# A change to a kernel

A Trainium2 kernel in raw Bass. Each change is traced through the code before it is run; then its result is given, and at the end why.

## The inputs

From the reference program:

~~~python
kernel_name = 'mk_decoder_postln_d1_seqx_r8_61fc00'
~~~

The reference program's inputs, by name, type and shape:

~~~text
x: float32 [4, 256, 256]
ctx_1024: float32 [4, 256, 128]
L0_attn_weight_qkv: float32 [3072, 256]
L0_attn_weight_proj: float32 [256, 2048]
L0_xattn_in_proj_w: float32 [256, 128]
L0_xattn_conv_w: float32 [256, 1, 4]
L0_xattn_conv_b: float32 [256]
L0_xattn_x_proj_w: float32 [40, 256]
L0_xattn_dt_proj_w: float32 [256, 8]
L0_xattn_dt_proj_b: float32 [256]
L0_xattn_A_log: float32 [256, 16]
L0_xattn_D: float32 [256]
L0_ffn_W_up: float32 [256, 256]
L0_ffn_W_down: float32 [256, 256]
L0_ffn_W_gate: float32 [8, 256]
L0_ffn_W_expert: float32 [256, 256]
~~~

## The kernel

This version passes the check below. Parts that the changes do not touch are left out, as marked.

~~~python
from contextlib import ExitStack
import concourse.bass as bass
from concourse import mybir
ALU = mybir.AluOpType
ACT = mybir.ActivationFunctionType
AX = mybir.AxisListType
F32 = mybir.dt.float32
F16 = mybir.dt.float16
BF16 = mybir.dt.bfloat16
I32 = mybir.dt.int32
P = 128
B, S, HID = 4, 256, 256
NH, NKV, D = 16, 4, 128
QPG = NH // NKV
GW = (QPG + 2) * D
NG = B * NKV
T = B * S
KT = HID // P
DM, NS, DC, DTR = 128, 16, 4, 8
DT = 256 // P
NE = 8
# ... lines 22 to 27 stand in the diff
Y_OUT = 1.0 / 256.0
MASKED = -3.0e38
SMALL = 0.01
def batch_group(i):
    return (i // NKV, i % NKV) if isinstance(i, int) else ((i >> 2) & 3, i & 3)
def decoder_kernel(nc, xT, x, wqkvT, wpT, ctxT, inT, conv_w, conv_b, xprojT, dtT, dt_b, A_log, D_skip,
                   upT, downT, gateT, expert, out):
    bc_rows = nc.dram_tensor("bc_rows", (2 * NS, T), F32, kind="Internal").ap()
    with ExitStack() as ctx:
        def sb(name, shape, dt=F32):
            return ctx.enter_context(nc.sbuf_tensor(name, shape, dt))
        def sem(name):
            return ctx.enter_context(nc.semaphore(name))
        xT_f = sb("xT_f", [P, KT, T])
        xT_hi = sb("xT_hi", [P, KT, T], F16)
# ... lines 43 to 49 left out
        resid = sb("resid", [P, B * KT, HID])
# ... lines 51 to 62 left out
        ident = sb("ident", [P, P])
# ... lines 64 to 68 left out
        cb = sb("cb", [P, DT])
        xp_w = sb("xp_w", [P, DT, DTR + 2 * NS])
        dt_w = sb("dt_w", [DTR, 2 * P])
        dtb = sb("dtb", [P, DT])
        a_mat = sb("a_mat", [P, DT, NS])
        d_col = sb("d_col", [P, DT])
        u = sb("u", [P, DT, T])
        dt = sb("dt", [P, DT, T])
        du = sb("du", [P, DT, T])
        y_acc = sb("y_acc", [P, DT, T])
        decay = sb("decay", [P, DT, T])
        drive = sb("drive", [P, DT, T])
        h_st = sb("h_st", [P, DT, B * (S + DC - 1)])
        b_row = sb("b_row", [P, T])
        c_row = sb("c_row", [P, 2, T])
# ... lines 84 to 96 stand in the diff
        top_s = sb("top_s", [P, 2 * B, 1])
        top_r = sb("top_r", [P, 2 * B, 1])
        rw = sb("rw", [P, 2 * B, 2])
        rw_sum = sb("rw_sum", [P, 2 * B, 1])
        ctx_sb = du[:, 0, :]
        x_pad = h_st[:].rearrange("p j (b l) -> p j b l", b=B)
        wq_flat = wqkv_f[:].rearrange("p k n -> p (k n)")
        z_silu = wq_flat[:, 0:2048].rearrange("p (t n) -> p t n", n=HID)
        gated = wq_flat[:, 2048:4096].rearrange("p (t n) -> p t n", n=HID)
        x2T = wq_flat[:, 4096:6144].rearrange("p (k t) -> p k t", k=KT)
        wp_flat = wp_f[:].rearrange("p h n -> p (h n)")
# ... lines 108 to 114 stand in the diff
        ps_pt = [bank[5], bank[6]]
        x_loaded, x_rest_loaded = sem("x_loaded"), sem("x_rest_loaded")
        wq0_loaded, wq1_loaded, wq_loaded = sem("wq0_loaded"), sem("wq1_loaded"), sem("wq_loaded")
        wp0_loaded, wp_loaded = sem("wp0_loaded"), sem("wp_loaded")
        ctx_loaded, cw_loaded, scanw_loaded, late_loaded = sem("ctx_loaded"), sem("cw_loaded"), sem("scanw_loaded"), sem("late_loaded")
        bc_stored, b_loaded, c_loaded, out_stored = sem("bc_stored"), sem("b_loaded"), sem("c_loaded"), sem("out_stored")
        pad_zeroed, consts, consts_b = sem("pad_zeroed"), sem("consts"), sem("consts_b")
        x_hi_done, x_lo_done, x_rest_lo = sem("x_hi_done"), sem("x_lo_done"), sem("x_rest_lo")
        wq_hi_done, wq_lo_done = sem("wq_hi_done"), sem("wq_lo_done")
        wp_hi_done, wp_lo_done = sem("wp_hi_done"), sem("wp_lo_done")
        in_done, pad_done, conv0_done, conv1_done, u_done = (sem("in_done"), sem("pad_done"), sem("conv0_done"),
                                                             sem("conv1_done"), sem("u_done"))
        xp_done, xdbl_done, dtp_done, dt_out = sem("xp_done"), sem("xdbl_done"), sem("dtp_done"), sem("dt_out")
        sp_exp, sp_ln, series0, a_exp, a_done = sem("sp_exp"), sem("sp_ln"), sem("series0"), sem("a_exp"), sem("a_done")
        series1, dt_log, dt_ready, du_done = sem("series1"), sem("dt_log"), sem("dt_ready"), sem("du_done")
        qk_ready, v_ready, qk_hi, qkv_out = sem("qk_ready"), sem("v_ready"), sem("qk_hi"), sem("qkv_out")
        scores_ready, max_done, exp_done = sem("scores_ready"), sem("max_done"), sem("exp_done")
        rsum_ready, probs_ready = sem("rsum_ready"), sem("probs_ready")
# ... lines 133 to 145 stand in the diff
            return bank[3 + unit if isinstance(i, int) and i == 0 else 3]
        block = ctx.enter_context(nc.Block())
        def loop(engine, start, end):
            return nc.Fori(start, end, engines=[engine], hint_back_edge=True)
        @block.sync
        def _(sp):
            xT_v = xT.rearrange("(k p) t -> p k t", p=P)
            wq_v = wqkvT.rearrange("(k p) n -> p k n", p=P)
            wp_v = wpT.rearrange("(h p) n -> p h n", p=P)
            sp.dma_start(ctx_sb, ctxT).then_inc(ctx_loaded, 16)
            sp.dma_start(in_w[:], inT).then_inc(ctx_loaded, 16)
            sp.dma_start(xT_f[:, :, 0:S], xT_v[:, :, 0:S]).then_inc(x_loaded, 16)
            sp.dma_start(wqkv_f[:, :, 0:GW], wq_v[:, :, 0:GW]).then_inc(wq0_loaded, 16)
            sp.dma_start(cw[:], conv_w.rearrange("(j p) k -> p j k", p=P)).then_inc(cw_loaded, 16)
            sp.dma_start(wqkv_f[:, :, GW:2 * GW], wq_v[:, :, GW:2 * GW]).then_inc(wq1_loaded, 16)
            sp.dma_start(wp_f[:, 0:QPG, :], wp_v[:, 0:QPG, :]).then_inc(wp0_loaded, 16)
            with nc.allow_non_contiguous_dma(reason="three short columns"):
                sp.dma_start(cb[:], conv_b.rearrange("(j p) -> p j", p=P)).then_inc(scanw_loaded, 16)
                sp.dma_start(dtb[:], dt_b.rearrange("(j p) -> p j", p=P)).then_inc(scanw_loaded, 16)
                sp.dma_start(d_col[:], D_skip.rearrange("(j p) -> p j", p=P)).then_inc(scanw_loaded, 16)
            sp.dma_start(xp_w[:], xprojT.rearrange("(j p) n -> p j n", p=P)).then_inc(scanw_loaded, 16)
            sp.dma_start(dt_w[:], dtT).then_inc(scanw_loaded, 16)
            sp.dma_start(a_mat[:], A_log.rearrange("(j p) n -> p j n", p=P)).then_inc(scanw_loaded, 16)
            sp.dma_start(wqkv_f[:, :, 2 * GW:], wq_v[:, :, 2 * GW:]).then_inc(wq_loaded, 16)
            sp.dma_start(wp_f[:, QPG:, :], wp_v[:, QPG:, :]).then_inc(wp_loaded, 16)
            sp.dma_start(xT_f[:, :, S:], xT_v[:, :, S:]).then_inc(x_rest_loaded, 16)
# ... lines 172 to 179 stand in the diff
            sp.dma_start(b_row[:], bc_rows[0:1, :].broadcast_to((P, T))).then_inc(b_loaded, 16)
            sp.dma_start(c_row[:, 0, :], bc_rows[NS:NS + 1, :].broadcast_to((P, T))).then_inc(c_loaded, 16)
            sp.wait_ge(c_loaded, 16)
            sp.dma_start(c_row[:, 1, :], bc_rows[NS + 1:NS + 2, :].broadcast_to((P, T))).then_inc(c_loaded, 16)
            with sp.Fori(1, NS - 2, 2) as n:
                for m in range(2):
                    sp.wait_ge(drive_ready, 2 * n + 2 * m)
                    sp.dma_start(b_row[:], bc_rows[bass.ds(n + m, 1), :].broadcast_to((P, T))).then_inc(b_loaded, 16)
                    sp.wait_ge(c_loaded, 16 * n + 16 * (m + 1))
                    sp.wait_ge(hc_ready, 2 * n + 2 * m)
                    sp.dma_start(c_row[:, m, :], bc_rows[bass.ds(n + (NS + 1 + m), 1), :].broadcast_to((P, T))
                                 ).then_inc(c_loaded, 16)
            sp.wait_ge(drive_ready, 2 * NS - 2)
            sp.dma_start(b_row[:], bc_rows[NS - 1:NS, :].broadcast_to((P, T))).then_inc(b_loaded, 16)
            out_v = out.rearrange("b (a p) n -> b p a n", p=P)
            for b in range(B):
                sp.wait_ge(y_ready, 2 * b + 2)
                sp.dma_start(out_v[b], res3[:, 2 * b:2 * b + 2, :]).then_inc(out_stored, 16)
            sp.wait_ge(out_stored, 16 * B)
        @block.tensor
        def _(pe):
            def products(o, lhs, rhs, start=True, stop=True, skip=False):
                n = len(lhs)
                for k in range(n):
                    (lh, ll), (rh, rl) = lhs[k], rhs[k]
# ... lines 205 to 208 left out
            def wq(g, off):
                return [(wqkv_hi[:, k, bass.ds(g * GW + off, D)], wqkv_lo[:, k, bass.ds(g * GW + off, D)]) for k in range(KT)]
            def xt(at, n):
                return [(xT_hi[:, k, bass.ds(at, n)], xT_lo[:, k, bass.ds(at, n)]) for k in range(KT)]
# ... lines 213 to 217 left out
            def k_unit(i):
                b, g = batch_group(i)
                products(ps_qkv(i, 2)[:, 0:S], wq(g, QPG * D), xt(b * S, S)).then_inc(qk_ready, 1)
# ... lines 221 to 296 left out
            def step(i, last=False, at=lambda place: None):
                transposes(i, 0)
                pe.wait_ge(qkv_out, 4 * i + 4)
                transposes(i, 1)
                at("q01")
                if not last:
                    q_unit(i + 1, 0)
                pv(i, 0)
                pv(i, 1)
                at("pv1")
                transposes(i, 2)
                transposes(i, 3)
                if not last:
                    pe.wait_ge(qkv_out, 4 * i + 5)
                    at("q23")
                    q_unit(i + 1, 1)
                at("pr01")
                project(i, 0)
                at("k")
                if not last:
                    pe.wait_ge(qkv_out, 4 * i + 6)
                    k_unit(i + 1)
                pv(i, 2)
                pv(i, 3)
                at("pv3")
                if not last:
                    pe.wait_ge(qkv_out, 4 * i + 7)
                    pe.wait_ge(exp_done, 4 * i + 4)
                    scores(i + 1)
                    at("v")
                    v_unit(i + 1)
                at("pr23")
                project(i, 1)
                at("end")
            def in_step0(place):
                if place == "q01":
                    pe.wait_ge(wq_lo_done, 2)
                elif place == "pr01":
                    pe.wait_ge(wp_lo_done, 1)
                elif place == "v":
                    pe.wait_ge(pt_out, QPG)
# ... lines 338 to 341 left out
                elif place == "end":
                    pe.wait_ge(xdbl_done, 2)
            def in_step1(place):
                if place == "q01":
                    pe.wait_ge(wq_lo_done, 3)
                elif place == "pr01":
                    pe.wait_ge(wp_lo_done, 2)
                elif place == "k":
# ... lines 350 to 410 stand in the diff
                act.wait_ge(in_done, 2 * j + c + 1)
                act.activation(x_pad[:, j, 2 * c:2 * c + 2, DC - 1:],
                               bank[4 + 2 * j + c][:].rearrange("p (b l) -> p b l", b=2), ACT.Copy).then_inc(pad_done, 1)
            def wq_high(g):
                w = slice(g * GW, (g + 1) * GW)
                act.activation(wqkv_hi[:, :, w], wqkv_f[:, :, w], ACT.Copy, scale=W_SCALE).then_inc(wq_hi_done, 1)
            act.wait_ge(x_loaded, 16)
            act.activation(xT_hi[:, :, 0:S], xT_f[:, :, 0:S], ACT.Copy).then_inc(x_hi_done, 1)
# ... lines 419 to 426 left out
            def qk_high(i, unit):
                act.wait_ge(qk_ready, 3 * i + unit + 1)
                o, n = ((q_hi[:, 0:512], 512), (q_hi[:, 512:1024], 512), (k_hi[:], 256))[unit]
                act.activation(o, ps_qkv(i, unit)[:, 0:n], ACT.Copy, scale=QK_OUT).then_inc(qk_hi, 1)
# ... lines 431 to 450 left out
            def scan_decay(n, j):
                act.wait_ge(scan_done, 2 * n + j + 1)
                act.activation(decay[:, j, :].rearrange("p (b l) -> p b l", b=B)[:, :, 1:],
                               dt[:, j, :].rearrange("p (b l) -> p b l", b=B)[:, :, 1:], ACT.Exp,
                               scale=a_mat[:, j, bass.ds(n, 1)]).then_inc(decay_ready, 1)
# ... lines 456 to 461 left out
            def step(i, slot, last=False):
                pt_copy(i, 0)
                pt_copy(i, 1)
                if not last:
                    qk_high(i + 1, 0)
                o_high(i, 0)
                pt_copy(i, 2)
                pt_copy(i, 3)
                if not last:
                    slot("q23")
                    qk_high(i + 1, 1)
                slot("k")
                if not last:
                    qk_high(i + 1, 2)
                slot("o")
                o_high(i, 1)
                if not last:
                    for h in range(QPG):
                        exps(i + 1, h)
                slot("end")
            def in_step0(slot):
                if slot == "k":
# ... lines 484 to 486 left out
                    act.activation(a_mat[:], a_mat[:], ACT.Exp).then_inc(a_exp, 1)
                if slot == "o":
                    act.wait_ge(conv0_done, DC)
                    act.activation(u[:, 0, :], decay[:, 0, :], ACT.Silu, bias=cb[:, 0:1]).then_inc(u_done, 1)
                    act.wait_ge(conv1_done, 2 * DC - 1)
                    act.activation(u[:, 1, :], decay[:, 1, :], ACT.Silu, bias=cb[:, 1:2]).then_inc(u_done, 1)
                if slot == "end":
                    for c in range(2):
                        act.wait_ge(xp_done, c + 1)
                        act.activation(xdbl[:, c * 512:(c + 1) * 512], bank[5 + c][0:DTR + 2 * NS, :],
                                       ACT.Copy).then_inc(xdbl_done, 1)
            def dt_copy(j, c):
                act.wait_ge(dtp_done, 2 * j + c + 1)
                w = slice(c * 512, (c + 1) * 512)
                act.activation(decay[:, j, w], bank[5 + c][:], ACT.Abs, bias=dtb[:, j:j + 1])
                act.activation(du[:, j, w], bank[5 + c][:], ACT.Relu, bias=dtb[:, j:j + 1]).then_inc(dt_out, 1)
            def soft_exp(j):
                act.wait_ge(dt_out, 2 * j + 2)
                act.activation(decay[:, j, :], decay[:, j, :], ACT.Exp, scale=-1.0).then_inc(sp_exp, 1)
            def soft_log(j):
                act.wait_ge(sp_exp, j + 1)
                act.activation(dt[:, j, :], decay[:, j, :], ACT.Ln, bias=1.0).then_inc(sp_ln, 1)
            def in_step1(slot):
                if slot == "k":
# ... lines 511 to 521 stand in the diff
                    soft_log(1)
                    act.preload_act_table(ACT.Exp)
            def in_step3(slot):
                if slot == "k":
                    act.wait_ge(a_done, 1)
                    act.wait_ge(dt_ready, 1)
                if slot == "o":
                    act.wait_ge(dt_ready, 2)
                scan_slots(0)(slot)
            def scan_slots(n):
                return lambda slot: scan_decay(n, "ko".index(slot)) if slot in "ko" else None
            step(0, in_step0)
            step(1, in_step1)
            step(2, in_step2)
            step(LAG, in_step3)
# ... lines 537 to 559 stand in the diff
            dve.tensor_tensor(xT_lo[:, :, 0:S], xT_f[:, :, 0:S], xT_hi[:, :, 0:S], ALU.subtract).then_inc(x_lo_done, 1)
            def wq_low(g):
                dve.wait_ge(wq_hi_done, g + 1)
                w = slice(g * GW, (g + 1) * GW)
                dve.scalar_tensor_tensor(out=wqkv_lo[:, :, w], in0=wqkv_f[:, :, w], scalar=W_SCALE, in1=wqkv_hi[:, :, w],
                                         op0=ALU.mult, op1=ALU.subtract).then_inc(wq_lo_done, 1)
            def wp_low(g):
                dve.wait_ge(wp_hi_done, g + 1)
                w = slice(g * QPG, (g + 1) * QPG)
                dve.scalar_tensor_tensor(out=wp_lo[:, w, :], in0=wp_f[:, w, :], scalar=W_SCALE, in1=wp_hi[:, w, :],
                                         op0=ALU.mult, op1=ALU.subtract).then_inc(wp_lo_done, 1)
            def conv_tap(k):
                acc = decay[:, 0, :].rearrange("p (b l) -> p b l", b=B)
                if k == 0:
# ... lines 574 to 576 left out
                    dve.tensor_scalar(acc, x_pad[:, 0, :, 0:S], cw[:, 0, 0:1], None, ALU.mult).then_inc(conv0_done, 1)
                else:
                    dve.wait_ge(conv0_done, k)
                    dve.scalar_tensor_tensor(out=acc, in0=x_pad[:, 0, :, k:k + S], scalar=cw[:, 0, k:k + 1], in1=acc,
                                             op0=ALU.mult, op1=ALU.add).then_inc(conv0_done, 1)
# ... lines 582 to 596 left out
            def normalise_probs(i, h):
                dve.wait_ge(exp_done, 4 * i + h + 1)
# ... lines 599 to 601 left out
                dve.tensor_scalar(e_sb[:, h, P:], e_sb[:, h, P:], rsum[:, h, 1:2], None, ALU.mult).then_inc(probs_ready, 1)
            def add_projection(i):
                dve.wait_ge(proj_done, 2 * i + 2)
                if not (isinstance(i, int) and i == 0):
                    dve.wait_ge(proj_added, i)
                r = resid[:, bass.ds(batch_group(i)[0] * 2, 2), :].rearrange("p a n -> p (a n)")
                dve.scalar_tensor_tensor(out=r, in0=ps_proj[:], scalar=Y_OUT, in1=r, op0=ALU.mult,
                                         op1=ALU.add).then_inc(proj_added, 1)
            def o_low(i, pair):
                dve.wait_ge(o_hi_done, 2 * i + pair + 1)
                dve.tensor_tensor(o_lo[:, 2 * pair:2 * pair + 2, :].rearrange("p h s -> p (h s)"), ps_o[:],
                                  o_hi[:, 2 * pair:2 * pair + 2, :].rearrange("p h s -> p (h s)"),
                                  ALU.subtract).then_inc(o_lo_done, 1)
            def scan(n, j):
# ... lines 616 to 622 stand in the diff
                dve.wait_ge(scan_done, 2 * n + j + 3)
                dve.wait_ge(c_loaded, 16 * n + 16)
                dve.tensor_tensor(h_st[:, j, 0:T], h_st[:, j, 0:T], c_row[:, bass.ds(n & 1, 1), :].rearrange("p a t -> p (a t)"),
                                  ALU.mult).then_inc(hc_ready, 1)
            conv_tap(0)
            wq_low(0)
# ... lines 629 to 637 left out
            def step(i, slot, last=False):
                normalise_probs(i, 2)
                normalise_probs(i, 3)
                slot(0)
                if not last:
                    qkv_low(i + 1, 0)
                if not (isinstance(i, int) and i == 0):
                    add_projection(i - 1)
                o_low(i, 0)
                slot(1)
                if not last:
                    qkv_low(i + 1, 1)
                slot(2)
                if not last:
                    qkv_low(i + 1, 2)
                slot(3)
                o_low(i, 1)
                if not last:
                    row_max(i + 1)
                    normalise_probs(i + 1, 0)
                    v_copy(i + 1)
                    normalise_probs(i + 1, 1)
# ... lines 660 to 690 left out
            def in_step1(slot):
                if slot == 0:
                    dve.wait_ge(late_loaded, 16 * 5)
# ... lines 694 to 698 left out
            def in_step2(slot):
                if slot == 0:
                    series_of_tile0()
                if slot == 3:
                    softplus(0)
            def in_step3(slot):
                if slot == 1:
                    softplus(1)
                scan_slots(0)(slot)
            def scan_slots(n):
                def slot(s):
                    if s >= 2 or not (isinstance(n, int) and n == 0):
                        (scan, times_c)[s % 2](*((n - 1, 1) if s < 2 else (n, 0)))
                return slot
            step(0, in_step0)
            step(1, in_step1)
            step(2, in_step2)
# ... lines 716 to 764 stand in the diff
                dve.wait_ge(route_exp, b + 1)
                dve.tensor_tensor(top_s[:, two, :], top_e[:, two, 0:1], top_e[:, two, 1:2], ALU.add).then_inc(route, 1)
                dve.wait_ge(route, n + 4)
                dve.reciprocal(top_r[:, two, :], top_s[:, two, :]).then_inc(route, 1)
                dve.wait_ge(route, n + 5)
                dve.tensor_tensor(rw[:, two, :], top_e[:, two, :], top_r[:, two, :].broadcast_to((P, 2, 2)),
# ... lines 771 to 788 stand in the diff
            pool.memset(mask_f[:], 0.0).then_inc(consts, 1)
            pool.memset(mhalf[:], -0.5)
            pool.memset(ident[:], 0.0).then_inc(consts, 1)
            pool.wait_ge(consts, 2)
            pool.affine_select(out=ident[:], in_=ident[:], compare_op=ALU.not_equal, fill=1.0, base=0, pattern=[[-1, P]],
# ... lines 794 to 797 left out
            pool.tensor_copy(ident_b[:], ident[:]).then_inc(consts_b, 1)
            pool.tensor_copy(mask_b[:], mask_f[:]).then_inc(consts_b, 1)
            def wq_high(g):
                w = slice(g * GW, (g + 1) * GW)
                pool.tensor_scalar(wqkv_hi[:, :, w], wqkv_f[:, :, w], W_SCALE, 1.0, ALU.mult, ALU.mult).then_inc(wq_hi_done, 1)
            def wp_high(g):
                w = slice(g * QPG, (g + 1) * QPG)
                pool.tensor_scalar(wp_hi[:, w, :], wp_f[:, w, :], W_SCALE, 1.0, ALU.mult, ALU.mult).then_inc(wp_hi_done, 1)
# ... lines 806 to 833 left out
            for j in range(DT):
                pool.wait_ge(u_done, j + 1)
                pool.tensor_scalar(y_acc[:, j, :], u[:, j, :], d_col[:, j:j + 1], 1.0, ALU.mult, ALU.mult).then_inc(acc_done, 1)
            def dt_u(j):
                pool.wait_ge(dt_ready, j + 1)
                pool.tensor_tensor(du[:, j, :], dt[:, j, :], u[:, j, :], ALU.mult).then_inc(du_done, 1)
            def drive_in(n, j):
                pool.wait_ge(b_loaded, 16 * n + 16)
                pool.wait_ge(scan_done, 2 * n + j + 1)
                pool.tensor_tensor(drive[:, j, :], du[:, j, :], b_row[:], ALU.mult).then_inc(drive_ready, 1)
            def accumulate(n, j):
                pool.wait_ge(hc_ready, 2 * n + j + 1)
                pool.wait_ge(acc_done, 2 * n + j + 1)
                pool.tensor_tensor(y_acc[:, j, :], y_acc[:, j, :], h_st[:, j, 0:T], ALU.add).then_inc(acc_done, 1)
            e, r = decay[:, 1, :], drive[:, 1, :]
            pool.wait_ge(sp_exp, 2)
            pool.tensor_scalar(r, e, 1.0 / 3.0, -0.5, ALU.mult, ALU.add).then_inc(series1, 1)
            pool.wait_ge(series1, 1)
            pool.tensor_tensor(r, r, e, ALU.mult).then_inc(series1, 1)
            pool.wait_ge(series1, 2)
            pool.tensor_scalar(r, r, 1.0, 1.0, ALU.mult, ALU.add).then_inc(series1, 1)
            pool.wait_ge(series1, 3)
            pool.tensor_tensor(r, r, e, ALU.mult).then_inc(series1, 1)
            for j in range(DT):
# ... lines 858 to 877 stand in the diff
    import numpy as np
    import concourse.bacc as bacc
    from concourse.bass_utils import run_bass_kernel_spmd
    x2 = np.asarray(x).reshape(B * S, HID)
    layout = {
        "xT": x2.T, "x": x2, "wqkvT": np.asarray(L0_attn_weight_qkv).T, "wpT": np.asarray(L0_attn_weight_proj).T,
        "ctxT": np.asarray(ctx_1024).reshape(B * S, DM).T, "inT": np.asarray(L0_xattn_in_proj_w).T,
# ... lines 885 to 887 left out
        "gateT": np.asarray(L0_ffn_W_gate).T, "expert": L0_ffn_W_expert,
# ... lines 889 to 899 left out
~~~

## The check

Each version is built for the chip and then run in the instruction-level simulator with its race detector on. The run must end, and the outputs must be finite and agree with the reference within bounds. A version can fail by a data race, a semaphore race, a deadlock, NaN or inf, wrong values, a read of memory that it has not written, or a refusal by the build. The simulator fills memory that was never written with NaN and refuses most reads of bytes that still belong to an earlier tile.

## Change 1, to the kernel above

~~~diff
--- before.py
+++ after.py
@@ -22,6 +22,8 @@
 EPS = 1e-5
 PE, ACTE, DVE, POOL = (mybir.EngineType.PE, mybir.EngineType.Activation, mybir.EngineType.DVE, mybir.EngineType.Pool)
 LAG = 3
+PE_TILE = DT * (NG - 1 - LAG) - 1
+TILES = DT * NS
 W_SCALE = 64.0
 QK_OUT = float(D) ** -0.25 / W_SCALE
 V_OUT = 1.0 / 16.0
@@ -84,13 +86,13 @@
         xdbl = sb("xdbl", [DTR + 2 * NS, T])
         up_w = sb("up_w", [P, KT, HID])
         down_w = sb("down_w", [P, KT, HID])
-        gate_w = sb("gate_w", [P, KT, NE])
-        exp_w = sb("exp_w", [P, KT, HID])
+        exp_w = sb("exp_w", [P, KT, HID + NE])
         stats = sb("stats", [P, 2 * B, 6])
         mv = sb("mv", [P, 2 * B, 2])
+        rstd = sb("rstd", [P, 2 * B])
         veps = sb("veps", [P, 2 * B])
-        rstd = sb("rstd", [P, 2 * B])
         mhalf = sb("mhalf", [P, 2 * B])
+        shift = sb("shift", [P, 2 * B])
         top = sb("top", [P, 2 * B, 8])
         top_d = sb("top_d", [P, 2 * B, 2])
         top_e = sb("top_e", [P, 2 * B, 2])
@@ -108,7 +110,9 @@
         hidden = wp_flat[:, 0:2048].rearrange("p (k t) -> p k t", k=KT)
         res3 = wp_flat[:, 2048:4096].rearrange("p (t n) -> p t n", n=HID)
         res2 = y_acc[:].rearrange("p j (t n) -> p (j t) n", n=HID)
-        bank = [ctx.enter_context(nc.psum_tensor(f"bank{n}", [P, 512], F32)) for n in range(8)]
+        y_ps = ctx.enter_context(nc.psum_tensor("y_ps", [P, 4, 512], F32))
+        bank = [y_ps[:, n, :] for n in range(4)]
+        bank += [ctx.enter_context(nc.psum_tensor(f"bank{n}", [P, 512], F32))[:] for n in range(4, 8)]
         ps_s0 = bank[0][:].rearrange("p (h t) -> p h t", h=QPG)
         ps_s1 = [bank[1 + n][:].rearrange("p (h t) -> p h t", h=2) for n in range(2)]
         ps_proj, ps_o = bank[4], bank[7]
@@ -133,13 +137,14 @@
         pt_ready, pt_out = sem("pt_ready"), sem("pt_out")
         pv_done, o_hi_done, o_lo_done = sem("pv_done"), sem("o_hi_done"), sem("o_lo_done")
         proj_done, proj_added = sem("proj_done"), sem("proj_added")
-        decay_ready, drive_ready, scan_done, hc_ready, acc_done = (sem("decay_ready"), sem("drive_ready"), sem("scan_done"),
-                                                                   sem("hc_ready"), sem("acc_done"))
-        st_done, mv_done, veps_done, rstd_done = sem("st_done"), sem("mv_done"), sem("veps_done"), sem("rstd_done")
+        decay_ready, drive_ready, scan_done, hc_ready, acc_done, ysum_done = (
+            sem("decay_ready"), sem("drive_ready"), sem("scan_done"), sem("hc_ready"), sem("acc_done"), sem("ysum_done"))
+        st_done, mv_done, veps_done = sem("st_done"), sem("mv_done"), sem("veps_done")
+        rstd_done, shift_done = sem("rstd_done"), sem("shift_done")
         x1_ready, z_ready, gated_ready, gT_ready, res2_ready = (sem("x1_ready"), sem("z_ready"), sem("gated_ready"),
                                                                 sem("gT_ready"), sem("res2_ready"))
         x2_ready, x2T_ps, x2T_ready = sem("x2_ready"), sem("x2T_ps"), sem("x2T_ready")
-        up_done, relu_done, gates_done, moe_done = sem("up_done"), sem("relu_done"), sem("gates_done"), sem("moe_done")
+        up_done, relu_done, expert_done, down_done = sem("up_done"), sem("relu_done"), sem("expert_done"), sem("down_done")
         route, route_exp, mix_done, res3_ready, y_ready = (sem("route"), sem("route_exp"), sem("mix_done"),
                                                            sem("res3_ready"), sem("y_ready"))
         def ps_qkv(i, unit):
@@ -172,8 +177,8 @@
             sp.dma_start(resid[:], x.rearrange("(t p) n -> p t n", p=P)).then_inc(late_loaded, 16)
             sp.dma_start(up_w[:], upT.rearrange("(k p) n -> p k n", p=P)).then_inc(late_loaded, 16)
             sp.dma_start(down_w[:], downT.rearrange("(k p) n -> p k n", p=P)).then_inc(late_loaded, 16)
-            sp.dma_start(gate_w[:], gateT.rearrange("(k p) n -> p k n", p=P)).then_inc(late_loaded, 16)
-            sp.dma_start(exp_w[:], expert.rearrange("(k p) n -> p k n", p=P)).then_inc(late_loaded, 16)
+            sp.dma_start(exp_w[:, :, HID:], gateT.rearrange("(k p) n -> p k n", p=P)).then_inc(late_loaded, 16)
+            sp.dma_start(exp_w[:, :, 0:HID], expert.rearrange("(k p) n -> p k n", p=P)).then_inc(late_loaded, 16)
             sp.wait_ge(xdbl_done, 2)
             sp.dma_start(bc_rows, xdbl[DTR:, :]).then_inc(bc_stored, 16)
             sp.wait_ge(bc_stored, 16)
@@ -350,61 +355,95 @@
                     pe.wait_ge(pt_out, 2 * QPG)
                     dt_proj(0, 0)
                     dt_proj(0, 1)
-                elif place == "v":
-                    pe.wait_ge(dt_out, 1)
+                elif place == "end":
+                    pe.wait_ge(dt_out, 2)
+                    pe.wait_ge(wq_lo_done, NKV)
+                    pe.wait_ge(wp_lo_done, NKV)
+                    pe.wait_ge(x_rest_lo, 2)
+            def in_step2(place):
+                if place == "k":
+                    pe.wait_ge(pt_out, 3 * QPG)
                     dt_proj(1, 0)
-                    pe.wait_ge(dt_out, 2)
                     dt_proj(1, 1)
                 elif place == "end":
                     pe.wait_ge(dt_out, 4)
-                    pe.wait_ge(wq_lo_done, NKV)
-                    pe.wait_ge(wp_lo_done, NKV)
-                    pe.wait_ge(x_rest_lo, 2)
+            def in_last_step(place):
+                if place == "k":
+                    add_tile(PE_TILE)
+                elif place == "pr23":
+                    add_tile(PE_TILE + 1)
             step(0, at=in_step0)
             step(1, at=in_step1)
-            with loop(PE, 2, NG - 1) as i:
+            step(2, at=in_step2)
+            with loop(PE, 3, NG - 1) as i:
                 step(i)
-            step(NG - 1, last=True)
+            def add_tile(m):
+                j = m % DT
+                if m < PE_TILE + DT:
+                    pe.wait_ge(exp_done, 4 * NG)
+                    pe.wait_ge(qkv_out, 4 * NG)
+                pe.wait_ge(hc_ready, m + 1)
+                for c in range(2):
+                    a = pe.matmul(y_ps[:, 2 * j + c, :], ident[:], h_st[:, j, c * 512:(c + 1) * 512],
+                                  start=m < PE_TILE + DT, stop=m >= TILES - DT)
+                a.then_inc(ysum_done, 1)
+            step(NG - 1, last=True, at=in_last_step)
+            pe.wait_ge(acc_done, DT + PE_TILE)
+            for j in range(DT):
+                for c in range(2):
+                    pe.matmul(y_ps[:, 2 * j + c, :], ident[:], y_acc[:, j, c * 512:(c + 1) * 512], start=False, stop=False)
+            for m in range(PE_TILE + 2, TILES):
+                add_tile(m)
             pe.wait_ge(late_loaded, 16 * 5)
+            pe.wait_ge(proj_added, NG)
             for b in range(B):
                 pe.wait_ge(gated_ready, b + 1)
                 for a in range(2):
                     for j in range(2):
-                        m = pe.transpose(bank[b][:, a * HID + j * P:a * HID + (j + 1) * P],
+                        m = pe.transpose(bank[4 + b][:, a * HID + j * P:a * HID + (j + 1) * P],
                                          gated[:, 2 * b + j, a * P:(a + 1) * P], ident[:])
                 m.then_inc(gT_ready, 1)
-            pe.wait_ge(proj_added, NG)
-            for b in range(B):
+            def x2_transposes(b):
                 pe.wait_ge(x2_ready, 2 * b + 2)
                 for k in range(KT):
                     for a in range(2):
-                        m = pe.transpose(bank[4 + b][:, k * S + a * P:k * S + (a + 1) * P],
+                        m = pe.transpose(bank[b][:, k * S + a * P:k * S + (a + 1) * P],
                                          res2[:, 2 * b + a, k * P:(k + 1) * P], ident[:])
                 m.then_inc(x2T_ps, 1)
-            for b in range(B):
+            def up(b):
                 pe.wait_ge(x2T_ready, b + 1)
                 for o in range(2):
                     for k in range(KT):
-                        m = pe.matmul(bank[b][:, o * S:(o + 1) * S], up_w[:, k, o * P:(o + 1) * P],
+                        m = pe.matmul(bank[4 + b][:, o * S:(o + 1) * S], up_w[:, k, o * P:(o + 1) * P],
                                       x2T[:, k, b * S:(b + 1) * S], start=k == 0, stop=k == KT - 1)
                 m.then_inc(up_done, 1)
-                for t in range(2 * b, 2 * b + 2):
+            def expert_and_down(b):
+                for t in (2 * b, 2 * b + 1):
+                    if t < 4:
+                        pe.wait_ge(x2T_ready, t + 1)
+                    else:
+                        pe.wait_ge(mix_done, 4 * ((t - 4) // 2) + t % 2 + 1)
                     for k in range(KT):
-                        m = pe.matmul(bank[4][:, t * NE:(t + 1) * NE], x2T[:, k, t * P:(t + 1) * P], gate_w[:, k, :],
+                        m = pe.matmul(bank[t % 4][:, 0:HID + NE], x2T[:, k, t * P:(t + 1) * P], exp_w[:, k, :],
                                       start=k == 0, stop=k == KT - 1)
-                m.then_inc(gates_done, 1)
-            for t in range(2 * B):
-                o = bank[(5, 6, 7, 0, 1, 2)[t % 6]]
-                pe.wait_ge(relu_done, t // 2 + 1 if t < 6 else B)
-                if t == 3:
-                    pe.wait_ge(relu_done, 3)
-                if t >= 6:
-                    pe.wait_ge(mix_done, 2 * (t - 5))
-                for k in range(KT):
-                    pe.matmul(o[:, 0:HID], hidden[:, k, t * P:(t + 1) * P], down_w[:, k, :], start=k == 0, stop=k == KT - 1)
-                for k in range(KT):
-                    m = pe.matmul(o[:, HID:], x2T[:, k, t * P:(t + 1) * P], exp_w[:, k, :], start=k == 0, stop=k == KT - 1)
-                m.then_inc(moe_done, 1)
+                    m.then_inc(expert_done, 1)
+                pe.wait_ge(relu_done, b + 1)
+                for t in (2 * b, 2 * b + 1):
+                    for k in range(KT):
+                        m = pe.matmul(bank[4 + b][:, (t % 2) * HID:(t % 2 + 1) * HID], hidden[:, k, t * P:(t + 1) * P],
+                                      down_w[:, k, :], start=k == 0, stop=k == KT - 1)
+                m.then_inc(down_done, 1)
+            x2_transposes(0)
+            x2_transposes(1)
+            up(0)
+            x2_transposes(2)
+            up(1)
+            x2_transposes(3)
+            up(2)
+            expert_and_down(0)
+            up(3)
+            for b in range(1, B):
+                expert_and_down(b)
         @block.scalar
         def _(act):
             def pad(j, c):
@@ -511,11 +550,10 @@
                     dt_copy(0, 0)
                     dt_copy(0, 1)
                     soft_exp(0)
-                if slot == "end":
+            def in_step2(slot):
+                if slot == "k":
                     dt_copy(1, 0)
                     dt_copy(1, 1)
-            def in_step2(slot):
-                if slot == "q23":
                     soft_exp(1)
                 if slot == "o":
                     soft_log(0)
@@ -537,23 +575,52 @@
             with loop(ACTE, LAG + 1, NG - 1) as i:
                 step(i, scan_slots(i - LAG))
             step(NG - 1, scan_slots(NG - 1 - LAG), last=True)
-            for n in range(NS - LAG, NS):
+            def x1(b):
+                act.wait_ge(shift_done, b + 1)
+                for t in (2 * b, 2 * b + 1):
+                    act.activation(resid[:, t, :], resid[:, t, :], ACT.Identity, bias=shift[:, t:t + 1],
+                                   scale=rstd[:, t:t + 1]).then_inc(x1_ready, 1)
+            for n in range(NG - LAG, NS):
                 for j in range(DT):
                     scan_decay(n, j)
+                if n == NG - LAG:
+                    x1(0)
+                    x1(1)
+                elif n == NS - 2:
+                    x1(2)
+                    x1(3)
             for b in range(B):
                 act.wait_ge(x1_ready, 2 * b + 2)
                 act.activation(z_silu[:, 2 * b:2 * b + 2, :], resid[:, 2 * b:2 * b + 2, :], ACT.Silu).then_inc(z_ready, 1)
-            for b in range(B):
+            act.preload_act_table(ACT.Exp)
+            def x2T_copy(b):
                 act.wait_ge(x2T_ps, b + 1)
-                act.activation(x2T[:, :, b * S:(b + 1) * S], bank[4 + b][:].rearrange("p (k s) -> p k s", k=KT),
+                act.activation(x2T[:, :, b * S:(b + 1) * S], bank[b].rearrange("p (k s) -> p k s", k=KT),
                                ACT.Copy).then_inc(x2T_ready, 1)
-            for b in range(B):
+            def relu(b):
                 act.wait_ge(up_done, b + 1)
-                act.activation(hidden[:, :, b * S:(b + 1) * S], bank[b][:].rearrange("p (k s) -> p k s", k=KT),
+                act.activation(hidden[:, :, b * S:(b + 1) * S], bank[4 + b].rearrange("p (k s) -> p k s", k=KT),
                                ACT.Relu).then_inc(relu_done, 1)
-            for b in range(B):
+            def route_exps(b):
                 act.wait_ge(route, 7 * b + 3)
                 act.activation(top_e[:, 2 * b:2 * b + 2, :], top_d[:, 2 * b:2 * b + 2, :], ACT.Exp).then_inc(route_exp, 1)
+            def last_norm(b):
+                act.wait_ge(shift_done, B + b + 1)
+                for t in (2 * b, 2 * b + 1):
+                    act.activation(res3[:, t, :], res3[:, t, :], ACT.Identity, bias=shift[:, t:t + 1],
+                                   scale=rstd[:, t:t + 1]).then_inc(y_ready, 1)
+            x2T_copy(0)
+            x2T_copy(1)
+            relu(0)
+            x2T_copy(2)
+            relu(1)
+            x2T_copy(3)
+            relu(2)
+            route_exps(0)
+            relu(3)
+            for b in range(1, B):
+                route_exps(b)
+                last_norm(b - 1)
         @block.vector
         def _(dve):
             dve.wait_ge(x_hi_done, 1)
@@ -616,7 +683,10 @@
                 m = 2 * n + j
                 dve.wait_ge(decay_ready, m + 1)
                 dve.wait_ge(drive_ready, m + 1)
-                dve.wait_ge(acc_done, m + 1)
+                if isinstance(m, int) and m >= PE_TILE + DT:
+                    dve.wait_ge(ysum_done, m - DT - PE_TILE + 1)
+                else:
+                    dve.wait_ge(acc_done, m + 1)
                 dve.tensor_tensor_scan(h_st[:, j, 0:T], decay[:, j, :], drive[:, j, :], 0.0, ALU.mult,
                                        ALU.add).then_inc(scan_done, 1)
             def times_c(n, j):
@@ -716,49 +786,65 @@
             step(LAG, in_step3)
             with loop(DVE, LAG + 1, NG - 1) as i:
                 step(i, scan_slots(i - LAG))
-            step(NG - 1, scan_slots(NG - 1 - LAG), last=True)
-            add_projection(NG - 1)
-            dve.wait_ge(proj_added, NG)
-            for n in range(NS - LAG, NS):
-                for s in range(4):
-                    scan_slots(n)(s)
-            scan(NS - 1, 1)
-            times_c(NS - 1, 1)
-            def moments(buf, nth, ready=None, per=1):
-                for t in range(2 * B):
-                    if ready is not None:
-                        dve.wait_ge(ready, (t // per) + 1)
+            def batch_moments(buf, nth, b):
+                n, two = B * nth + b, slice(2 * b, 2 * b + 2)
+                for t in (2 * b, 2 * b + 1):
                     dve.bn_stats(stats[:, t, :], buf[:, t, :]).then_inc(st_done, 1)
-                    if t % 2:
-                        dve.wait_ge(st_done, 8 * nth + t + 1)
-                        for s in (t - 1, t):
-                            dve.bn_aggr(mv[:, s, :], stats[:, s, :]).then_inc(mv_done, 1)
-            def normalise(buf, nth, done):
-                for t in range(2 * B):
-                    dve.wait_ge(rstd_done, 4 * nth + t // 2 + 1)
+                dve.wait_ge(st_done, 2 * n + 2)
+                for t in (2 * b, 2 * b + 1):
+                    dve.bn_aggr(mv[:, t, :], stats[:, t, :]).then_inc(mv_done, 1)
+                dve.wait_ge(mv_done, 2 * n + 2)
+                dve.tensor_scalar(veps[:, two], mv[:, two, 1], EPS, None, ALU.add).then_inc(veps_done, 1)
+            def mean_shift(nth, b):
+                two = slice(2 * b, 2 * b + 2)
+                dve.wait_ge(rstd_done, B * nth + b + 1)
+                dve.scalar_tensor_tensor(out=shift[:, two], in0=mv[:, two, 0], scalar=-1.0, in1=rstd[:, two],
+                                         op0=ALU.mult, op1=ALU.mult).then_inc(shift_done, 1)
+            def normalise(buf, nth, b, done):
+                dve.wait_ge(rstd_done, B * nth + b + 1)
+                for t in (2 * b, 2 * b + 1):
                     dve.tensor_scalar(buf[:, t, :], buf[:, t, :], mv[:, t, 0:1], rstd[:, t:t + 1], ALU.subtract,
                                       ALU.mult).then_inc(done, 1)
-            moments(resid, 0)
-            normalise(resid, 0, x1_ready)
-            dve.wait_ge(acc_done, 2 * NS + 2)
+            def in_last_step(slot):
+                scan_slots(NG - 1 - LAG)(slot)
+                if slot == 2:
+                    batch_moments(resid, 0, 0)
+                    batch_moments(resid, 0, 1)
+            step(NG - 1, in_last_step, last=True)
+            batch_moments(resid, 0, 2)
+            for m in range(PE_TILE + 2, TILES):
+                n, j = divmod(m, DT)
+                scan(n, j)
+                times_c(n, j)
+                if m == PE_TILE + 2:
+                    for b in range(B - 1):
+                        mean_shift(0, b)
+                elif m == PE_TILE + 3:
+                    add_projection(NG - 1)
+                    dve.wait_ge(proj_added, NG)
+                    batch_moments(resid, 0, B - 1)
+                elif m == PE_TILE + 4:
+                    mean_shift(0, B - 1)
+            dve.wait_ge(ysum_done, TILES - PE_TILE)
+            gate_in = y_ps[:].rearrange("p (j c) (b l) -> p (c b) j l", j=DT, b=2)
             for b in range(B):
                 dve.wait_ge(z_ready, b + 1)
-                dve.tensor_tensor(gated[:, 2 * b:2 * b + 2, :], y_acc[:, :, b * S:(b + 1) * S], z_silu[:, 2 * b:2 * b + 2, :],
+                dve.tensor_tensor(gated[:, 2 * b:2 * b + 2, :], gate_in[:, b, :, :], z_silu[:, 2 * b:2 * b + 2, :],
                                   ALU.mult).then_inc(gated_ready, 1)
-            dve.wait_ge(gated_ready, B)
             dve.wait_ge(x1_ready, 2 * B)
             for b in range(B):
+                two = slice(2 * b, 2 * b + 2)
                 dve.wait_ge(gT_ready, b + 1)
-                dve.tensor_tensor(res2[:, 2 * b:2 * b + 2, :], bank[b][:].rearrange("p (a n) -> p a n", a=2),
-                                  resid[:, 2 * b:2 * b + 2, :], ALU.add).then_inc(res2_ready, 1)
-            moments(res2, 1, res2_ready, 2)
-            normalise(res2, 1, x2_ready)
+                dve.tensor_tensor(res2[:, two, :], bank[4 + b].rearrange("p (a n) -> p a n", a=2),
+                                  resid[:, two, :], ALU.add).then_inc(res2_ready, 1)
+                dve.wait_ge(res2_ready, b + 1)
+                batch_moments(res2, 1, b)
+                normalise(res2, 1, b, x2_ready)
             for b in range(B):
-                n = 7 * b
-                two = slice(2 * b, 2 * b + 2)
-                dve.wait_ge(gates_done, B)
+                n, two = 7 * b, slice(2 * b, 2 * b + 2)
                 for t in (2 * b, 2 * b + 1):
-                    dve.max(top[:, t, :], bank[4][:, t * NE:(t + 1) * NE]).then_inc(route, 1)
+                    dve.wait_ge(expert_done, t + 1)
+                    dve.max(top[:, t, :], bank[t % 4][:, HID:HID + NE]).then_inc(route, 1)
                 dve.wait_ge(route, n + 2)
                 dve.tensor_tensor(top_d[:, two, :], top[:, two, 0:2], top[:, two, 0:1].broadcast_to((P, 2, 2)),
                                   ALU.subtract).then_inc(route, 1)
@@ -771,18 +857,22 @@
                                   ALU.mult).then_inc(route, 1)
                 dve.wait_ge(route, n + 6)
                 dve.tensor_tensor(rw_sum[:, two, :], rw[:, two, 0:1], rw[:, two, 1:2], ALU.add).then_inc(route, 1)
-            dve.wait_ge(x2_ready, 2 * B)
-            for t in range(2 * B):
-                o = bank[(5, 6, 7, 0, 1, 2)[t % 6]]
-                dve.wait_ge(moe_done, t + 1)
-                dve.wait_ge(route, 7 * (t // 2) + 7)
-                dve.scalar_tensor_tensor(out=res3[:, t, :], in0=o[:, HID:], scalar=rw_sum[:, t, :], in1=res2[:, t, :],
-                                         op0=ALU.mult, op1=ALU.add).then_inc(mix_done, 1)
-                dve.wait_ge(mix_done, 2 * t + 1)
-                dve.tensor_tensor(res3[:, t, :], o[:, 0:HID], res3[:, t, :], ALU.add).then_inc(mix_done, 1)
-            dve.wait_ge(mix_done, 4 * B)
-            moments(res3, 2)
-            normalise(res3, 2, y_ready)
+                dve.wait_ge(route, n + 7)
+                dve.wait_ge(x2_ready, 2 * b + 2)
+                for t in (2 * b, 2 * b + 1):
+                    dve.scalar_tensor_tensor(out=res3[:, t, :], in0=bank[t % 4][:, 0:HID], scalar=rw_sum[:, t, :],
+                                             in1=res2[:, t, :], op0=ALU.mult, op1=ALU.add).then_inc(mix_done, 1)
+                dve.wait_ge(down_done, b + 1)
+                dve.wait_ge(mix_done, 4 * b + 2)
+                for t in (2 * b, 2 * b + 1):
+                    dve.tensor_tensor(res3[:, t, :], bank[4 + b][:, (t % 2) * HID:(t % 2 + 1) * HID], res3[:, t, :],
+                                      ALU.add).then_inc(mix_done, 1)
+                dve.wait_ge(mix_done, 4 * b + 4)
+                batch_moments(res3, 2, b)
+                if b < B - 1:
+                    mean_shift(2, b)
+                else:
+                    normalise(res3, 2, b, y_ready)
         @block.gpsimd
         def _(pool):
             pool.memset(x_pad[:, :, :, 0:DC - 1], 0.0).then_inc(pad_zeroed, 1)
@@ -858,20 +948,26 @@
                 dt_u(j)
                 pool.wait_ge(du_done, j + 1)
                 drive_in(0, j)
-            with loop(POOL, 0, NS - 1) as n:
+            def inverse_std(nth, b):
+                n, two = B * nth + b, slice(2 * b, 2 * b + 2)
+                pool.wait_ge(veps_done, n + 1)
+                pool.tensor_tensor(rstd[:, two], veps[:, two], mhalf[:, two], ALU.pow).then_inc(rstd_done, 1)
+            last = PE_TILE // DT
+            with loop(POOL, 0, last) as n:
                 for j in range(DT):
                     accumulate(n, j)
                     drive_in(n + 1, j)
-            for j in range(DT):
-                accumulate(NS - 1, j)
-            for nth in range(3):
-                for b in range(B):
-                    n = 4 * nth + b
-                    two = slice(2 * b, 2 * b + 2)
-                    pool.wait_ge(mv_done, 2 * n + 2)
-                    pool.tensor_scalar(veps[:, two], mv[:, two, 1], EPS, None, ALU.add).then_inc(veps_done, 1)
-                    pool.wait_ge(veps_done, n + 1)
-                    pool.tensor_tensor(rstd[:, two], veps[:, two], mhalf[:, two], ALU.pow).then_inc(rstd_done, 1)
+            accumulate(last, 0)
+            for n in range(last, NS - 1):
+                for j in range(DT):
+                    if DT * (n + 1) + j == PE_TILE + 4:
+                        for b in range(B - 1):
+                            inverse_std(0, b)
+                    elif DT * (n + 1) + j == PE_TILE + 6:
+                        inverse_std(0, B - 1)
+                    drive_in(n + 1, j)
+            for b in range(B, 3 * B):
+                inverse_std(*divmod(b, B))
 def kernel(x, ctx_1024, L0_attn_weight_qkv, L0_attn_weight_proj, L0_xattn_in_proj_w, L0_xattn_conv_w, L0_xattn_conv_b,
            L0_xattn_x_proj_w, L0_xattn_dt_proj_w, L0_xattn_dt_proj_b, L0_xattn_A_log, L0_xattn_D, L0_ffn_W_up, L0_ffn_W_down,
            L0_ffn_W_gate, L0_ffn_W_expert):
~~~

### Trace

1. The diff, hunk by hunk.
- Constants: PE_TILE = 2*(16-1-3)-1 = 23, TILES = 32.
- SBUF: gate_w folds into exp_w [P, KT, 264]; `shift` is new.
- PSUM: banks 0-3 become one tensor y_ps, and `bank` now holds APs.
- Semaphores: ysum_done, shift_done, expert_done and down_done are new; gates_done and moe_done go.
- SP: gate and expert loads both target exp_w, with five late loads still.
- PE: dt_proj(1) moves to step 2; add_tile sums scan tiles 23..31 into y_ps; the tail is re-banked and interleaved.
- ACT: dt_copy(1) moves; x1 and last_norm apply the norms with `shift`.
- DVE: scan waits change; batch_moments, mean_shift and normalise run per batch.
- Pool: accumulate stops at tile 22; inverse_std only computes pow.

2. Widths. exp_w is 256+8 = 264 columns, although `rw` and `bank[t % 4][:, 0:HID + NE]` might suggest more. 264 fp32 is 1056 bytes, inside a 2 KiB bank. The loads fill 0:256 and 256:264, and PE waits `late_loaded, 16 * 5`. Written before read.

3. dt_proj(1). Does it overwrite banks 5 and 6 while they are in use? Step 1 ends with `pe.wait_ge(dt_out, 2)`, so tile 0's copies are out. In step 2 at "k", `pt_out, 3 * QPG` = 12 covers transposes 0..3 of step 2; "end" waits dt_out 4 before step 3 transposes. ACT takes dt_copy(1) at its own "k", after its pt_copy calls. No cycle: PE at "k" needs only ACT work already issued.

4. Pool's share. The loop over n = 0..10 accumulates tiles 0..21, and `accumulate(last, 0)` adds tile 22: 23 tiles. acc_done starts with 2 from the y_acc initialisation, so it reaches 25 = DT + PE_TILE, the value PE waits on. drive_in covers n = 1..11 in the loop and 12..15 after it.

5. Scan tiles on DVE. The dynamic loop i = 4..14 has n = 1..11 and ends with tile 22. Step 15 runs tiles 23 and 24, waiting acc_done 24 and 25 (accumulate 21 and 22). Then 25..31: tile 25 waits ysum_done 25-2-23+1 = 1, which is add_tile(23); tile 31 waits 7, add_tile(29). Each h_st half is read before it is overwritten.

6. PE sums. add_tile(23) opens banks 2 and 3, add_tile(24) banks 0 and 1, each with start over a whole bank. Scores and qkv used these banks; exp_done 64 and qkv_out 64 stand before them. The later y_acc matmuls and tiles 25..31 use start=False. Each group covers its own bank, so no zero region is cleared under another group, which the Trainium skill's PSUM page names as the hazard. Nine increments match `TILES - PE_TILE` = 9.

7. Does add_tile(23) inside step 15 close a cycle? It needs hc_ready 24, times_c(11,1), in DVE slot 1, after o_low(15,0), which needs PE work issued earlier. add_tile(24) needs hc_ready 25, in slot 3, before o_low(15,1). PE's project(15,1) follows. No cycle.

8. First norm. DVE waits rstd_done 1..3 after tile 25; Pool runs inverse_std(0,0..2) just before drive 27, after drive 26, which needs scan 24. That is available. ACT's x1(0) comes after decay 27, which needs scan 25, also available. For batch 3, DVE waits after tile 27; Pool serves it before drive 29, after drive 28, which needs scan 26. Closed. resid batch 2 was finished at add_projection(11); proj_added 14 has been waited on in step 15.

9. Gate. gate_in maps batch b to bank 2j + b//2, columns (b%2)*256; the merged (c b) stride is 256. One PSUM input, one SBUF input. Gated transposes write banks 4..7 after proj_added 16 and after the waits of pv and project showed 5, 6 and 7 read.

10. Bank reuse by experts. Tile t = 4 takes bank 0 and waits mix_done 1; t = 5 waits 2; t = 6 waits 5; t = 7 waits 6. Each is the mix that reads the old tile's expert columns, issued after the max on the same bank. down writes bank 4+b after relu_done b+1. The route_exps and relu order on ACT matches PE's: relu(3) needs up(3), which waits on nothing later.

11. Statistics reuse. veps for nth 1 is written after DVE passed rstd_done for nth 0; rstd for nth 1 after x1_ready 8; shift for nth 2 after x1_ready 8. All ordered.

12. Last norm and y_ready. ACT's last_norm(b) increments `y_ready` twice for b = 0, 1, 2, six in all. DVE's `normalise(res3, 2, b, y_ready)` increments the same semaphore twice for b = 3. SP waits 2, 4, 6, 8 and stores batches 0..3. Can the third wait, y_ready >= 6, be met without last_norm(2)? ACT issues `route_exps(3)` and then `last_norm(2)`. DVE's batch 3 needs route_exp 4, which comes before last_norm(2) on ACT, then down_done 4, mix_done 16 and rstd_done 12. None of these depends on last_norm(2).

13. With last_norm(0) and (1) done, y_ready is 4. If ACT lags in last_norm(2) while DVE finishes its batch 3 pair, the count becomes 6 and SP stores res3 tiles 4 and 5 while ACT still rewrites them. The overview page of the Trainium skill says engines run in parallel and synchronise only through semaphores, so no queue order repairs this. In likely timing ACT is earlier, since DVE has a long batch 3 chain after mean_shift(2,2), so values would probably come out right.

14. Weighing. The slots, banks and counts above all close. The one open place is y_ready: two unordered engines increment it and the waits at intermediate values 2, 4 and 6 cannot tell their increments apart. The ambiguity lies in the semaphore itself on every schedule; the data race on res3 follows only if the order flips. The forecast is a semaphore race report.

Verdict before the run: it fails with a semaphore race (chance of passing: 9 in 100).

### Result

The version failed with a semaphore race.

~~~text
SemaphoreRace: DVE (I-2358) increments semaphore 186:y_ready from 6 to 7 and is not ordered after SP (I-136)'s wait for it >= 6, which can be met by Activation (I-1648) (incremented it to 5), Activation (I-1649) (incremented it to 6) and also by Activation (I-1648) (incremented it to 5) and this update: on hardware the wait may pass after either.
~~~

## Trying a fix

Step 13 found it: Activation's I-1648 and I-1649 take y_ready to 5 and 6, while DVE's I-2358 (6 to 7) follows neither them nor SP's I-136. Batch 3's DVE norm must first wait for all six ACT increments, 2 * (B - 1).

~~~diff
--- before.py
+++ after.py
@@ -873,4 +873,5 @@
                     mean_shift(2, b)
                 else:
+                    dve.wait_ge(y_ready, 2 * b)
                     normalise(res3, 2, b, y_ready)
         @block.gpsimd
~~~

At b = 3 DVE waits for 6, reachable only through last_norm(0..2), so both DVE increments follow everything SP's waits for 2, 4 and 6 count. No cycle: last_norm(2) needs shift_done 7, sent in batch 2, and route_exps(3) needs route 24, sent earlier in batch 3. SP still ends at 8. The remaining risk is a data race or value error that the first report hid; the stop came near the end. Chance of passing: 90 in 100.

The patched version passed the check.

The run confirms that the added wait, the sole edit, clears the report, that no deadlock follows and that the outputs hold; it was not run on a chip. It cures the fault: DVE's pair now follows ACT's six increments, which SP's earlier waits count. The price is an overlap, since DVE's batch 3 norm may no longer run beside `last_norm(2)`, although the two touch different `res3` tiles.

## Why change 1 failed

The rule: an increment that a wait for at least a count does not count, but that could meet it in place of those that it counts, is safe only if it is ordered after the wait, or after the increments that the wait counted. Before the change DVE alone incremented `y_ready`, in tile order, so its own queue gave that order.

The output of a chip could be wrong: SP could store `res3` tiles 4 and 5 before ACT has normalised both. That order was not run.

The trace in hindsight. The forecast was right. Step 12 decided it, by asking whether `y_ready` >= 6 can be met without `last_norm(2)` and listing what DVE's batch 3 really waits for.

Step 14 is false in "waits at intermediate values 2, 4 and 6 cannot tell their increments apart". Only the wait for 6 is ambiguous. DVE's last pair follows `route_exp` 4, and ACT's queue, strict FIFO by the Trainium skill's PSUM page, holds `last_norm(0)` and `last_norm(1)` ahead of `route_exps(3)`; so 2 and 4 are reached by ACT alone, as step 13's "y_ready is 4" implies.

Step 13's guess that ACT is earlier agrees with the order in the message. The patched version keeps the other code, so its pass shows that the simulator's check finds no fault in the code that steps 3 to 11 read.

To carry over. When part of a per-batch loop moves to another engine but keeps its completion semaphore, check for each intermediate wait whether either engine's increments can arrive early and meet it in place of those that it counts.
